# A change to a kernel

A Trainium2 kernel in raw Bass. Each change is traced through the code before it is run; then its result is given, and at the end why.

## The inputs

From the reference program:

~~~python
kernel_name = 'mk_decoder_postln_d1_seqx_r8_7a4528'
~~~

The reference program's inputs, by name, type and shape:

~~~text
x: float32 [4, 256, 512]
ctx_4096: float32 [4, 1601, 512]
L0_attn_wq: float32 [512, 6144]
L0_attn_wkv: float32 [512, 8256]
L0_attn_wo: float32 [4096, 512]
L0_xattn_Wq: float32 [512, 512]
L0_xattn_bq: float32 [512]
L0_xattn_Wk: float32 [512, 512]
L0_xattn_bk: float32 [512]
L0_ffn_w_gate: float32 [256, 512]
L0_ffn_s_wgate: float32 [256]
L0_ffn_w_up: float32 [256, 512]
L0_ffn_s_wup: float32 [256]
L0_ffn_w_down: float32 [512, 256]
L0_ffn_s_wdown: float32 [512]
L0_ffn_inv_gate: float32 [512]
L0_ffn_inv_up: float32 [512]
L0_ffn_inv_inter: float32 [256]
~~~

## The kernel

This version passes the check below. Parts that the changes do not touch are left out, as marked.

~~~python
from contextlib import ExitStack
import concourse.bass as bass
from concourse import mybir
ALU = mybir.AluOpType
ACT = mybir.ActivationFunctionType
F32 = mybir.dt.float32
F32R = mybir.dt.float32r
BF16 = mybir.dt.bfloat16
I32 = mybir.dt.int32
AX_X = mybir.AxisListType.X
P = 128
B, S, D = 4, 256, 512
# ... lines 13 to 27 left out
FNT = 13
# ... lines 29 to 58 left out
FFN_PIECES = 6
# ... lines 60 to 74 left out
def build(nc, x_rows, x_cols, w_stream, xa_wq, xa_wk, xa_bq, xa_bk, f_cols, f_rows, ffn_w, ffn_rows, ident_in, out):
    ctx = ExitStack()
    with ctx:
# ... lines 78 to 259 left out
        def landed_count(b, k):
            slot = k % RAW
            ffn = pieces_in(FNT + FFN_PIECES, slot) - pieces_in(FNT, slot)
            if type(b) is int and b == 0 and k < FNT:
                ffn = 0
            return 16 * pieces_in(PER_B, slot) * b + 16 * ((W_PIECES + FT_PIECES) // RAW + ffn + k // RAW + 1)
# ... lines 266 to 277 left out
        def _(sp):
# ... lines 279 to 302 left out
            def context(b, last):
# ... lines 304 to 310 left out
                for k in range(FNT if last else PER_B):
# ... lines 312 to 320 left out
                    elif first and k < FNT + RAW:
                        sp.wait_ge(w_lo, N2 + FNT - FFN_PIECES + last_of(FNT + FFN_PIECES, k % RAW) - FNT + 1)
                    elif k >= RAW:
# ... lines 324 to 337 left out
        def _(pool):
# ... lines 339 to 358 left out
            def smoothed(f, t):
# ... lines 360 to 363 left out
                elif type(f) is int and f == B - 1:
                    n, _, _ = g_use(f - 1, 4)
                    pool.wait_ge(g_mm, n + 1)
                elif type(f) is int and f == 0:
# ... lines 368 to 392 left out
        def _(act):
# ... lines 394 to 459 left out
                        first_columns(range(*early[s]), 0 if s < 12 else 12)
            with act.Fori(0, NG - 1) as g:
                group(g, False)
            group(NG - 1, True)
            def fetch(b, ks):
                for k in ks:
                    if k < FNT:
                        act.wait_ge(b_mm, B_USES * b + (2 * (k // DC) + 2))
                    elif k >= 16:
                        act.wait_ge(pv_x, PV_GROUPS * b + NT * (f_piece(k) // 4 + 1))
                    else:
                        act.wait_ge(b_mm, B_USES * b + 2 * FTC)
                    high2(f_dst(k), k % RAW, landed_count(b, k))
            def ffn_weights(a, z):
                for i in range(a, z):
                    slot = (FNT + i) % RAW
                    high2(ffn_dst(i), slot, 16 * ((W_PIECES + FT_PIECES) // RAW + (FNT + i) // RAW + 1))
            def transposed(f, t):
                for w in range(2):
                    n, _, g = g_use(f, 3 * t + w)
                    act.wait_ge(g_mm, n + 1)
                    nc.scalar.activation(qt8[:, w, :, :].rearrange("p c t -> p (c t)"), pj[g][:, :], ACT.Identity,
                                         bias=neg_magic).then_inc(g_free[g], 1)
            def transposed_inner(f, t):
                n, _, g = g_use(f, 6 + 2 * t)
                act.wait_ge(g_mm, n + 1)
                nc.scalar.activation(qit[:, :, :].rearrange("p c t -> p (c t)"), pj[g][:, 0:2 * P],
                                     ACT.Identity, bias=neg_magic).then_inc(g_free[g], 1)
            def exp_gate(f, t):
                act.wait_ge(gate_done, NT * f + (t + 1))
                nc.scalar.activation(silu[t], gate[t], ACT.Exp, scale=-1.0).then_inc(e_done, 1)
            def x1_high(b):
                for t in range(NT):
                    act.wait_ge(xq_mm, 4 * b + (t + 1))
                    nc.scalar.copy(x1t[:, 0, :, t * P:(t + 1) * P],
                                   ob[t][:, :].rearrange("p (c t) -> p c t", c=DC)).then_inc(x1t_hi, 1)
            def query_high(b, j):
                act.wait_ge(xq_mm, 4 * b + (3 + j))
                for o in range(2):
                    c = 2 * j + o
                    ins = nc.scalar.activation(qpt[:, 0, c, :], ob[j][:, o * S:(o + 1) * S], ACT.Identity,
                                               bias=qbias[:, c:c + 1])
                ins.then_inc(qp_hi, 1)
            def score_out(b, c, t):
                u = 2 * c + t
                w = min(FTW, CTX - c * FTW)
                if c == 0:
                    act.wait_ge(c_done, NT * b + (t + 1))
                act.wait_ge(b_mm, B_USES * b + (u + 1))
                nc.scalar.activation(xs[:, t, c * FTW:c * FTW + w], bx[u % 4][:, 0:w], ACT.Identity,
                                     bias=cb[:, t:t + 1]).then_inc(s_out, 1)
            def exp_scores(b, t):
                act.wait_ge(xb_done, NT * b + (t + 1))
                nc.scalar.activation(xs[:, t, 0:CTX], xs[:, t, 0:CTX], ACT.Exp, bias=xbias[:, t:t + 1],
                                     scale=XSCALE, accum_out=xsum[:, t:t + 1]).then_inc(x_exp, 1)
            def probs_high(b, k, tail):
                u = 2 * FTC + k
                w = P * (4 if tile_group(k, tail)[0] < PVG - 1 else 1)
                act.wait_ge(b_mm, B_USES * b + (u + 1))
                if not (type(b) is int and b == 0 and k < 2):
                    act.wait_ge(pv_x, PV_GROUPS * b + (k - 1))
                nc.scalar.copy(ptx[:, k % 2, 0, 0:w], bx[u % 4][:, 0:w]).then_inc(ptx_hi, 1)
            def x2_norm(b, t, tail=False):
                act.wait_ge(n_done, b + 1 + (t if tail else 0))
                nc.scalar.activation(x_bf[t], x2[:, t, :], ACT.Identity, bias=shift2[:, t:t + 1],
                                     scale=nt[:, B, 4, t:t + 1]).then_inc(xb_read, 1)
                act.wait_ge(xb_read, NT * b + (t + 1))
                nc.scalar.activation(x2[:, t, :], x2[:, t, :], ACT.Identity, bias=shift2[:, t:t + 1],
                                     scale=nt[:, B, 4, t:t + 1]).then_inc(x2_done, 1)
            def store(f):
                act.wait_ge(y_done, NT * f + NT)
                act.dma_start(out[f], acc[:, :, :].rearrange("p (b t) d -> p b t d", b=B)[:, f])\
                   .then_inc(out_done, 16)
            def round_(b, attend, ahead, ffn):
                f = b - 1
                start = type(b) is int and b == 0
                if ahead:
                    x1_high(b + 1)
                if attend:
                    score_out(b, 1, 0)
# ... lines 540 to 555 stand in the diff
                    score_out(b, 3, 1)
                if ahead:
                    query_high(b + 1, 0)
                if ffn:
# ... lines 560 to 577 stand in the diff
                if ffn:
                    transposed_inner(f, 0)
                if attend:
                    if start:
                        ffn_weights(2, 4)
                    elif ahead:
                        fetch(b, range(13, 15))
                    probs_high(b, 3, not ahead)
                    if start:
                        ffn_weights(4, 6)
                    elif ahead:
                        fetch(b, range(15, 17))
                    probs_high(b, 4, not ahead)
                    if start:
                        fetch(b, range(13, 16))
                    elif ahead:
                        fetch(b, range(17, 19))
                    probs_high(b, 5, not ahead)
                if ffn:
                    transposed_inner(f, 1)
                if attend:
                    if start:
                        fetch(b, range(16, 19))
                    if ahead:
                        fetch(b, range(19, 21))
                    probs_high(b, 6, not ahead)
                    if ahead:
                        fetch(b, range(21, 23))
                    probs_high(b, 7, not ahead)
                    if ahead:
                        fetch(b, range(23, 29))
                        for t in range(NT):
                            score_out(b + 1, 0, t)
                        for t in range(NT):
# ... lines 612 to 618 stand in the diff
            first_columns(range(14, 16), 20)
            query_high(0, 0)
            query_high(0, 1)
            act.wait_ge(set_up, 2)
            for t in range(NT):
                score_out(0, 0, t)
            round_(0, True, True, False)
            with act.Fori(1, B - 1) as b:
                round_(b, True, True, True)
            round_(B - 1, True, False, True)
            round_(B, False, False, True)
        @block.vector
        def _(dve):
            dve.wait_ge(c_in, 16 * 3)
            for w, bias in enumerate((bkc, bqc)):
                for c in range(DC):
                    nc.vector.tensor_copy(bkb[:, w, c, :], bias[:, c:c + 1].to_broadcast([P, P])).then_inc(b_rep, 1)
            dve.wait_ge(mask_set, 2)
            for c in range(DC):
                dve.wait_ge(x_hi, c + 1)
                nc.vector.tensor_tensor(xt(1)[:, c, :], qkt[:, c // 2, c % 2, :], xt(0)[:, c, :].bitcast(F32),
                                        ALU.subtract).then_inc(x_lo, 1)
            for c in range(DC):
                dve.wait_ge(a_hi, c + 1)
                nc.vector.tensor_tensor(amat[:, 1, c, :], bank[2 + c][:, :], amat[:, 0, c, :].bitcast(F32),
                                        ALU.subtract).then_inc(a_out, 1)
            dve.wait_ge(a_mm, DC + 1)
            nc.vector.tensor_copy(u_row[:, :], bank[6][:, :]).then_inc(a_out, 1)
            dve.wait_ge(a_mm, DC + 2)
            nc.vector.tensor_copy(small[:, 40:45], bank[7][:, 0:DC + 1]).then_inc(a_out, 1)
            def group(g, last):
                plan = numbered(last)
                for s in range(SLOTS + 1):
                    if s > 0:
                        for k, e in plan[s - 1]:
                            if e[0] == "o":
                                dve.wait_ge(proj, IT_BLOCKS * g + (PRE_BLOCKS + k + 1))
                                if s == 25:
                                    dve.wait_ge(acc_in, 16)
                                nc.vector.tensor_tensor(acc[:, e[1], :], acc[:, e[1], :], pj[k % 2][:, :],
                                                        ALU.add).then_inc(acc_out, 1)
                    i = s - 3
                    if 0 <= i < UNITS:
                        h, b = i // B, i % B
                        dst = at[:, :, h, b * S:(b + 1) * S]
                        dve.wait_ge(at_hi, UNITS * g + (i + 1))
                        nc.vector.tensor_tensor(dst[:, 1, :], ob[i % 2][:, 0:S], dst[:, 0, :].bitcast(F32),
                                                ALU.subtract).then_inc(at_lo, 1)
                    i = s
                    if i < UNITS:
                        n = UNITS * g + (i + 1)
                        sck = sc[i % 2][:, 0:4 * P].rearrange("p (j k) -> p j k", k=2 * P)
                        dve.wait_ge(s_mm, n)
                        for a in (0, 2 * P):
                            ins = nc.vector.tensor_tensor(sc[i % 2][:, a:a + P], sc[i % 2][:, a:a + P], mask[:, :],
                                                          ALU.add)
                        ins.then_inc(masked, 1)
                        dve.wait_ge(masked, n)
                        nc.vector.reduce_max(nmax[:, i % 4, 0:1], sc[i % 2][:, 0:P], AX_X)
                        nc.vector.reduce_max(nmax[:, i % 4, 1:2], sc[i % 2][:, P:3 * P], AX_X).then_inc(maxed, 1)
                        dve.wait_ge(maxed, n)
                        nc.vector.tensor_scalar(nbias[:, i % 4, :], nmax[:, i % 4, :], -SCALE, None,
                                                ALU.mult).then_inc(biased, 1)
                        dve.wait_ge(exped, n)
                        nc.vector.reciprocal(rinv[:, i % 4, :], rsum[:, i % 4, :]).then_inc(inverted, 1)
                        dve.wait_ge(inverted, n)
                        for q in range(NT):
                            a, z = (0, P) if q == 0 else (P, 3 * P)
                            ins = nc.vector.tensor_scalar(prob[:, i % 4, a:z], prob[:, i % 4, a:z],
                                                          rinv[:, i % 4, q:q + 1], None, ALU.mult)
                        ins.then_inc(normed, 1)
                    if last and s == 18:
                        dve.wait_ge(acc_out, TT * (NG - 1) + 6)
                        first_norm(0)
                    if last and s == 19:
                        nc.vector.memset(neg_magic, -MAGIC).then_inc(set_up, 1)
                        nc.vector.memset(xs[:, :, CTX:SW], 0.0).then_inc(set_up, 1)
                        dve.wait_ge(acc_out, TT * NG)
            att, ffn_ = Chain(dve, a_step), Chain(dve, f_step)
            def measure(ch, place, t, src):
# ... lines 699 to 745 left out
            def quant_tile(f, t):
                for w in range(2):
                    dve.wait_ge(smooth, 2 * NT * f + (2 * t + w + 1))
                    q = quantise(ffn_, xq[:, w, :], col[:, 50:51], qsc[:, t, w, 0:1], qsc[:, t, w, 1:2])
                    if w == 0:
                        ffn_.step(q)
                q.then_inc(q_done, 1)
            def gate_up(f, t):
                n, _, g = g_use(f, 2 + 3 * t)
                dve.wait_ge(g_mm, n + 1)
                nc.vector.scalar_tensor_tensor(gate[t], pj[g][:, 0:FI], qsc[:, t, 0, 0:1], s_gu[:, 0, :], ALU.mult,
                                               ALU.mult).then_inc(gate_done, 1)
                nc.vector.scalar_tensor_tensor(up[t], pj[g][:, FI:2 * FI], qsc[:, t, 1, 0:1], s_gu[:, 1, :], ALU.mult,
                                               ALU.mult).then_inc(g_free[g], 1)
            def sigmoid(f, t):
                dve.wait_ge(e_done, NT * f + (t + 1))
                y = silu[t]
                ffn_.step(nc.vector.tensor_scalar(y, y, 1.0, None, ALU.add))
                ffn_.settle()
                ffn_.step(nc.vector.reciprocal(y, y))
# ... lines 766 to 797 left out
                spread(att, b, slice(0, NT))
                if b == 0:
                    for t, row in enumerate(rows):
                        att.step(norm(x1[:, t, :], row, b, t))
                for t, row in enumerate(rows):
                    norm(row, row, b, t).then_inc(x1_done, 1)
            def constants(b):
                if type(b) is int and b == 0:
                    att.settle()
                else:
                    dve.wait_ge(x1_rows, 16 * b)
                for t in range(NT):
                    att.step(nc.vector.scalar_tensor_tensor(junk[:, :], x1[:, t, :], 1.0, u_row[:, :], ALU.mult,
                                                            ALU.mult, accum_out=cb[:, t:t + 1]))
                    att.settle()
                for t in range(NT):
                    nc.vector.tensor_scalar(cb[:, t:t + 1], cb[:, t:t + 1], bqbk, None, ALU.add).then_inc(c_done, 1)
            def x1_low(b):
                for t in range(NT):
                    dve.wait_ge(x1t_hi, NT * b + (t + 1))
                    dst = x1t[:, :, :, t * P:(t + 1) * P]
                    nc.vector.tensor_tensor(dst[:, 1, :, :], ob[t][:, :].rearrange("p (c t) -> p c t", c=DC),
                                            dst[:, 0, :, :].bitcast(F32), ALU.subtract).then_inc(o_free[t], 1)
            def query_low(b, j):
                dve.wait_ge(qp_hi, 2 * b + (j + 1))
                for o in range(2):
                    c = 2 * j + o
                    ins = nc.vector.scalar_tensor_tensor(qpt[:, 1, c, :], ob[j][:, o * S:(o + 1) * S],
                                                         qbias[:, c:c + 1], qpt[:, 0, c, :].bitcast(F32),
                                                         ALU.add, ALU.subtract)
                    if o == 0:
                        att.step(ins)
                ins.then_inc(o_free[j], 1)
            def chunk_max(b, c, t):
                w = min(FTW, CTX - c * FTW)
                dve.wait_ge(s_out, 2 * FTC * b + (2 * c + t + 1))
                att.step(nc.vector.reduce_max(mx[:, t, c:c + 1], xs[:, t, c * FTW:c * FTW + w], AX_X))
            def row_max(t):
                att.settle()
                att.step(nc.vector.reduce_max(mxa[:, t:t + 1], mx[:, t, :], AX_X))
                att.settle()
                nc.vector.tensor_scalar(xbias[:, t:t + 1], mxa[:, t:t + 1], -XSCALE, None,
                                        ALU.mult).then_inc(xb_done, 1)
            def probs_low(b, k, tail):
                u = 2 * FTC + k
                w = P * (4 if tile_group(k, tail)[0] < PVG - 1 else 1)
                dve.wait_ge(ptx_hi, PV_GROUPS * b + (k + 1))
                nc.vector.tensor_tensor(ptx[:, k % 2, 1, 0:w], bx[u % 4][:, 0:w],
                                        ptx[:, k % 2, 0, 0:w].bitcast(F32), ALU.subtract).then_inc(ptx_lo, 1)
            def attended(b, t, tail):
                dve.wait_ge(x_exp, NT * b + (t + 1))
                att.step(nc.vector.reciprocal(xinv[:, t:t + 1], xsum[:, t:t + 1]))
                att.settle()
                ffn_.settle()
                dve.wait_ge(pv_x, PV_GROUPS * b + (PVG * (t + 1) if tail else PV_GROUPS - NT + t + 1))
                nc.vector.scalar_tensor_tensor(x2[:, t, :], ob[t][:, :], xinv[:, t:t + 1], acc[:, NT * b + t, :],
                                               ALU.mult, ALU.add).then_inc(o_free[t], 1)
                dve.wait_ge(o_free[t], o_count(b, 1 if tail else 3))
                measure(ffn_, B, t, x2[:, t, :])
            def x2_shift(a, z):
                nc.vector.scalar_tensor_tensor(shift2[:, a:z], mv[:, B, a:z, 0], -1.0, nt[:, B, 4, a:z],
                                               ALU.mult, ALU.mult).then_inc(n_done, 1)
            def y_norm(f, tail):
                for t in range(NT):
                    norm(acc[:, NT * f + t, :], y_rows(tail)[:, t, :], B, NT + t).then_inc(y_done, 1)
            A_PER, F_PER = 16, 63
            def round_(b, attend, ahead, ffn, a_base, f_base):
                f = b - 1
                att.start(a_base)
                ffn_.start(f_base)
                if type(b) is int and b == 0:
                    first_norm(2)
                if ffn and attend:
                    quant_tile(f, 0)
                if ahead:
                    x1_low(b + 1)
                if attend:
                    chunk_max(b, 0, 0)
                    chunk_max(b, 0, 1)
                    chunk_max(b, 1, 0)
# ... lines 878 to 890 stand in the diff
                        row_max(t)
# ... lines 892 to 898 stand in the diff
                if ffn:
                    quant_inner(f, 0)
                    gate_up(f, 1)
                if attend:
                    probs_low(b, 1, not ahead)
                if ahead:
                    query_low(b + 1, 1)
                if ffn:
                    sigmoid(f, 1)
                    inner_tile(f, 1)
                if attend:
                    probs_low(b, 2, not ahead)
                if attend:
                    probs_low(b, 3, not ahead)
                if ffn:
                    quant_inner(f, 1)
                if attend:
                    probs_low(b, 4, not ahead)
                if ffn:
                    residual_tile(f, 0, ahead)
                if ahead:
                    constants(b + 1)
                if attend:
                    probs_low(b, 5, not ahead)
                if ffn:
                    measure_y(f, 0, ahead)
                if attend and not ahead:
                    attended(b, 0, True)
                    spread(ffn_, B, slice(0, 1))
                    x2_shift(0, 1)
                if attend:
# ... lines 930 to 938 stand in the diff
                        spread(ffn_, B, slice(1, 2 * NT))
                        x2_shift(1, NT)
                    else:
                        attended(b, 0, False)
                        attended(b, 1, False)
                        spread(ffn_, B, slice(0, 2 * NT if ffn else NT))
# ... lines 945 to 951 stand in the diff
            att.start(0)
            group(NG - 1, True)
            x1_low(0)
            constants(0)
            query_low(0, 0)
            query_low(0, 1)
            first_norm(1)
            start = att.n
            round_(0, True, True, False, start, 0)
            a0, f0 = start + att.n, ffn_.n
            with dve.Fori(1, B - 1) as b:
                round_(b, True, True, True, A_PER * b + (a0 - A_PER), F_PER * b + (f0 - F_PER))
            assert (att.n, ffn_.n) == (A_PER, F_PER), (att.n, ffn_.n)
            round_(B - 1, True, False, True, a0 + 2 * A_PER, f0 + 2 * F_PER)
            f3 = f0 + 2 * F_PER + ffn_.n
            round_(B, False, False, True, 0, f3)
        @block.tensor
        def _(pe):
            def three(out_, lhs, rhs, steps, start=True, stop=True):
                n = len(steps) * 3
                k = 0
                for st in steps:
                    for a, b in ((0, 0), (0, 1), (1, 0)):
                        ins = nc.tensor.matmul(out_, lhs(a, st), rhs(b, st), start=start and k == 0,
                                               stop=stop and k == n - 1)
                        k += 1
                return ins
            wqn, wkn = v[:, 0:4, :], v[:, 4:8, :]
            for k in range(DC):
                pe.wait_ge(ab_in[k], 32)
                for c in range(DC):
                    ins = nc.tensor.matmul(bank[2 + c][:, :], wqn[:, k, c * P:(c + 1) * P], wkn[:, k, :],
                                           start=k == 0, stop=k == DC - 1)
                    if k == DC - 1:
                        ins.then_inc(a_mm, 1)
            pe.wait_ge(b_rep, 2 * DC)
            for k in range(DC):
                ins = nc.tensor.matmul(bank[6][:, :], bkb[:, 0, k, :], wqn[:, k, :], start=k == 0, stop=k == DC - 1)
            ins.then_inc(a_mm, 1)
            for c in range(DC):
                for k in range(DC):
                    nc.tensor.matmul(bank[7][:, c:c + 1], wkn[:, k, c * P:(c + 1) * P], bqc[:, k:k + 1],
                                     start=k == 0, stop=k == DC - 1)
            for k in range(DC):
                ins = nc.tensor.matmul(bank[7][:, DC:DC + 1], bkb[:, 1, k, :], bkc[:, k:k + 1],
                                       start=k == 0, stop=k == DC - 1)
            ins.then_inc(a_mm, 1)
            def project(e, out_):
                if e[0] == "qk":
                    h, j = e[1], e[2]
                    a = (j // 2) * HALF
                    return three(out_, lambda p_, c: qkw[:, p_, h % 2, j % 2, c * P:(c + 1) * P],
                                 lambda p_, c: xt(p_)[:, c, a:a + HALF], range(DC))
                if e[0] == "v":
                    return three(out_, lambda p_, c: xt(p_)[:, c, e[1] * P:(e[1] + 1) * P],
                                 lambda p_, c: wv(p_)[:, c, :], range(DC))
                return three(out_, lambda p_, h: at[:, p_, h, e[1] * P:(e[1] + 1) * P],
                             lambda p_, h: wo(p_)[:, h, :], range(HG))
            def free_count(n):
                return n
            pe.wait_ge(x_lo, DC)
            for k in range(PRE_BLOCKS):
                if k >= 2:
                    pe.wait_ge(qkv_out, k - 1)
                if k == 0:
                    pe.wait_ge(w_lo, 1)
                if k == 1:
                    pe.wait_ge(w_lo, 2)
                if k == 4:
                    pe.wait_ge(w_lo, 6)
                project(("qk", 0, k) if k < 4 else ("v", k - 4), pj[k % 2][:, :]).then_inc(proj, 1)
            pe.wait_ge(a_out, DC + 2)
            def group(g, last, first):
                plan = numbered(last)
                for s in range(SLOTS):
                    i = s - 2
                    if 0 <= i < UNITS:
                        n = UNITS * g
                        pe.wait_ge(normed, n + (i + 1))
                        if i >= 2 or not first:
# ... lines 1032 to 1047 left out
                    for k, e in plan[s]:
# ... lines 1049 to 1063 left out
                        elif e[0] == "v":
# ... lines 1065 to 1115 left out
            def scores(b, c, t):
# ... lines 1117 to 1123 left out
                elif not first:
# ... lines 1125 to 1179 left out
            def attend_rows(b, k, ahead):
# ... lines 1181 to 1187 left out
                elif t == 0:
# ... lines 1189 to 1194 left out
            def round_(b, attend, ahead, ffn):
                f = b - 1
                if attend:
# ... lines 1198 to 1203 left out
                if attend:
                    scores(b, 2, 0)
                    scores(b, 2, 1)
                if ffn:
# ... lines 1208 to 1210 left out
                if attend and not ahead:
                    scores(b, 3, 0)
                if ffn:
# ... lines 1214 to 1216 left out
                if attend:
                    scores(b, 3, 1)
                if ffn:
# ... lines 1220 to 1222 left out
                if attend:
                    transpose_p(b, 0, not ahead)
                if ffn:
                    products(f, 1)
                if attend:
# ... lines 1228 to 1230 left out
                for k in range(PV_GROUPS):
                    if ffn and k in rest:
                        rest[k]()
                    if attend:
# ... lines 1235 to 1302 left out
~~~

## The check

Each version is built for the chip and then run in the instruction-level simulator with its race detector on. The run must end, and the outputs must be finite and agree with the reference within bounds. A version can fail by a data race, a semaphore race, a deadlock, NaN or inf, wrong values, a read of memory that it has not written, or a refusal by the build. The simulator fills memory that was never written with NaN and refuses most reads of bytes that still belong to an earlier tile.

## Change 1, to the kernel above

~~~diff
--- before.py
+++ after.py
@@ -540,16 +540,17 @@
                     fetch(b, range(0, 2))
                     score_out(b, 1, 1)
                     score_out(b, 2, 0)
-                    fetch(b, range(2, 4))
+                    fetch(b, range(2, 5 if start else 4))
                     score_out(b, 2, 1)
                 if ffn:
                     transposed(f, 0)
                 if not attend:
                     x2_norm(f, 1, True)
-                if attend:
-                    fetch(b, range(4, 6))
+                    store(f - 1)
+                if attend:
+                    fetch(b, range(5, 8) if start else range(4, 6))
                     score_out(b, 3, 0)
-                    fetch(b, range(6, 7))
+                    fetch(b, range(8, 9) if start else range(6, 7))
                 if ffn:
                     exp_gate(f, 0)
                 if attend:
@@ -560,18 +561,19 @@
                     transposed(f, 1)
                 if attend:
                     exp_scores(b, 0)
-                    fetch(b, range(7, 8))
+                    fetch(b, range(9, 11) if start else range(7, 8))
                     exp_scores(b, 1)
-                    fetch(b, range(8, 9))
+                    if not start:
+                        fetch(b, range(8, 9))
                     probs_high(b, 0, not ahead)
-                    fetch(b, range(9, 10))
+                    fetch(b, range(11, 12) if start else range(9, 10))
                     probs_high(b, 1, not ahead)
                 if ahead:
                     query_high(b + 1, 1)
                 if ffn:
                     exp_gate(f, 1)
                 if attend:
-                    fetch(b, range(10, 13))
+                    fetch(b, range(12, 13) if start else range(10, 13))
                     if start:
                         ffn_weights(0, 2)
                     probs_high(b, 2, not ahead)
@@ -612,7 +614,7 @@
                             x2_norm(b, t)
                     else:
                         x2_norm(b, 0, True)
-                if ffn:
+                if ffn and (ahead or not attend):
                     store(f)
             first_columns(range(12, 14), 20)
             x1_high(0)
@@ -878,13 +880,18 @@
                     chunk_max(b, 1, 1)
                 if type(b) is int and b == 0:
                     first_norm(3)
-                if ffn:
+                if ffn and not attend:
+                    gate_up(f, 0)
+                    sigmoid(f, 0)
+                    quant_tile(f, 1)
+                    y_norm(f - 1, True)
+                elif ffn:
                     quant_tile(f, 1)
                 if attend:
                     chunk_max(b, 2, 0)
                     chunk_max(b, 2, 1)
-                if ffn:
-                    gate_up(f, 0)
+                    if ffn:
+                        gate_up(f, 0)
                 if attend:
                     for t in range(NT):
                         chunk_max(b, 3, t)
@@ -892,7 +899,8 @@
                 if ahead:
                     query_low(b + 1, 0)
                 if ffn:
-                    sigmoid(f, 0)
+                    if attend:
+                        sigmoid(f, 0)
                     inner_tile(f, 0)
                 if attend:
                     probs_low(b, 0, not ahead)
@@ -930,9 +938,11 @@
                     probs_low(b, 6, not ahead)
                 if ffn:
                     residual_tile(f, 1, ahead)
+                if attend:
+                    probs_low(b, 7, not ahead)
+                if ffn:
                     measure_y(f, 1, ahead)
                 if attend:
-                    probs_low(b, 7, not ahead)
                     if not ahead:
                         quant_tile(b, 0)
                         attended(b, 1, True)
@@ -945,7 +955,7 @@
                         x2_shift(0, NT)
                 else:
                     spread(ffn_, B, slice(NT, 2 * NT))
-                if ffn:
+                if ffn and (ahead or not attend):
                     y_norm(f, not ahead)
             with dve.Fori(0, NG - 1) as g:
                 group(g, False)
~~~

### Trace

1. The diff, hunk by hunk.
 - ACT `round_`, b = 0: prefetch pieces 2..12 move earlier between the `score_out`, `exp_scores` and `probs_high` calls. This touches `high2`, `f_dst(k)`, raw slots `k % RAW` and waits on `b_mm`.
 - ACT `round_`, `not attend`: `store(f - 1)` is added after `x2_norm(f, 1, True)`. It waits on `y_done`, issues the DMA from `acc` to `out`, and increments `out_done`.
 - ACT, end of round: `store(f)` is now under `if ffn and (ahead or not attend)`.
 - DVE, `ffn and not attend`: the order becomes `gate_up(f, 0)`, `sigmoid(f, 0)`, `quant_tile(f, 1)`, `y_norm(f - 1, True)`.
 - DVE: `gate_up(f, 0)` moves under `if attend`, and the later `sigmoid(f, 0)` is guarded by `attend`.
 - DVE: `probs_low(b, 7, ...)` moves ahead of `measure_y(f, 1, ahead)`.
 - DVE, end of round: `y_norm(f, not ahead)` gets the same guard as `store(f)`.

2. Prefetch in round 0. The old piece order was 0,1 / 2,3 / 4,5 / 6 / 7 / 8 / 9 / 10..12. The new order is 0,1 / 2..4 / 5..7 / 8 / 9,10 / 11 / 12. Each piece from 0 to 12 still appears once, ascending, and `ffn_weights(0, 2)` still follows piece 12. For b ≥ 1, `start` is false, so the old ranges stand: 2..3, 4..5, 6, 7, 8, 9, 10..12.

3. Could an earlier `fetch` block ACT before a `score_out` that the PE needs? The wait is `act.wait_ge(b_mm, B_USES * b + (2 * (k // DC) + 2))`, and DC = D/P = 4.
 - Piece 4 needs `b_mm` ≥ 4, meaning units u = 0..3. It sits after `score_out(0, 2, 0)` (u = 4), which already waited for 5.
 - Pieces 5..7 need 4, and `score_out(b, 2, 1)` before them waited for 6.
 - Piece 8 needs 6, and `score_out(b, 3, 0)` (u = 6) waited for 7.
 - Pieces 9 to 11 need 6.
 - Piece 12 needs 8, the last score unit, which `score_out(b, 3, 1)` already waited for.

 On `b_mm`, every one of these is met on arrival. The destination guard travels with each call, so no fetch overwrites a chunk still being read. The other wait, `landed_count`, depends on SP's stream and on `w_lo` from the Pool side; those lines are left out. The order of pieces is unchanged, so the counts keep their meaning.

4. `probs_low(b, 7, ...)` before `measure_y(f, 1, ahead)`. `probs_low` waits on `ptx_hi` ≥ 8b+8 if PV_GROUPS is 8 and increments `ptx_lo`; it makes no `Chain` step. ACT reaches `probs_high(b, 7, ...)` without a wait on `measure_y` in the printed part of the round. The step counts of `ffn_` and `att` in the loop body are unchanged, so the assertion `(A_PER, F_PER)` is not disturbed. `residual_tile` still comes before `measure_y`. This closes on the printed lines.

5. Which rounds run the moved tail code? The calls are `round_(0, True, True, False)`, the loop for b = 1 and 2 with all True, `round_(3, True, False, True)`, and `round_(4, False, False, True)`.
 - Rounds 1 and 2: `ahead` is True, so `y_norm(0)` and `y_norm(1)` run, each with two `y_done` increments. `y_done` reaches 4, and `store(0)` and `store(1)` wait for 2 and 4.
 - Round 3: `ahead` is False and `attend` is True, so `(ahead or not attend)` is False. Neither `y_norm(2)` nor `store(2)` runs, and `y_done` stays 4.
 - Round 4: f = 3, so `store(f - 1)` is `store(2)` and `y_norm(f - 1, True)` is `y_norm(2)`. At the end, `store(3)` and `y_norm(3)` run.

 Each row block is stored exactly once, so the bookkeeping closes. The placement within round 4 remains open.

6. ACT queue in round 4, in order:
 - `transposed(3, 0)`
 - `x2_norm(3, 1, True)`
 - `store(2)`, whose first line is `act.wait_ge(y_done, NT * f + NT)` = 2·2+2 = 6
 - `exp_gate(3, 0)`, the next `if ffn:` after the skipped `attend` block; it waits on `gate_done` ≥ 7 and increments `e_done`.

7. DVE queue in round 4, in order:
 - `gate_up(3, 0)`, which waits on `g_mm` and then increments `gate_done` to 7
 - `sigmoid(3, 0)`, whose first line is `dve.wait_ge(e_done, NT * f + (t + 1))` = 2·3+0+1 = 7
 - `quant_tile(3, 1)`
 - `y_norm(2, True)`, whose two `norm(...)` calls end in `.then_inc(y_done, 1)` and take `y_done` from 4 to 6.

8. Can `e_done` reach 7 without ACT passing `store(2)`? `exp_gate` increments it once per (f, t). Rounds 1, 2 and 3 give f = 0, 1, 2 with t = 0 and 1, which is 6 in all. The seventh increment is `exp_gate(3, 0)`. The end of round 3 on ACT has `x2_norm(b, 0, True)` but no `exp_gate`. The baseline `NT * f` in the passing wait agrees with six prior increments. So 7 comes only from the instruction after `store(2)` on ACT.

9. Can `y_done` reach 6 without DVE passing `sigmoid(3, 0)`? The only printed increments are in `y_norm`, and only two calls have finished by then, for a count of 4. The count `NT * f + NT` fits exactly one increment per row tile. `y_norm(2)` sits behind `sigmoid` on the same DVE stream.

10. Could ACT run past the blocked wait? `act.wait_ge` is in ACT's own instruction stream. The Trainium skill gives each engine its own stream and describes the ScalarE and VectorE queues as strict FIFO, so `exp_gate(3, 0)` cannot start while its stream stands at the wait in `store`. The same holds for `y_norm(2)` behind `sigmoid` on VectorE.

 This gives a cycle: ACT `store(2)` needs `y_done` 6 from DVE `y_norm(2)`, which stands behind `sigmoid(3, 0)`, which needs `e_done` 7 from ACT `exp_gate(3, 0)`, which stands behind `store(2)`. PE, Pool and SP increment neither semaphore in any printed line.

11. Remaining place: lifetime of `y_rows(True)` and of the statistics `mv[:, B, NT + t]` across the start of round 4, where ACT's `x2_norm` writes `x_bf[1]` and `x2[:, 1]`, and DVE writes `gate`, `up` and `xq`. The definition of `y_rows` is left out, so an alias cannot be judged. `y_norm(2)` never issues in round 4, so such an access would not be reached anyway.

12. Weighing. The prefetch move and the `probs_low` move close on their counts. The tail move makes a two-engine wait cycle with fixed values (4 against 6, 6 against 7), independent of timing. Rounds 0 to 3 keep the waits that order their printed accesses, so no earlier fault is seen. The forecast is that the run stops in `round_(B, False, False, True)` with ACT in `store(2)` and DVE in `sigmoid(3, 0)`.

Verdict before the run: it deadlocks (chance of passing: 3 in 100).

### Result

The version deadlocked.

~~~text
DeadlockException: Deadlock detected!
simulate(): machine quiescent with 25 timeline(s) still parked — deadlock:
  core 0 I-2270: parked on SemWait { wait: SyncWait { sync_type: semaphore, id: 171, ant_name: Some("y_done"), wait_mode: sem_ge_imm, wait_value: Some(6), wait_reg: None }, receive_overhead_ns: 4 }
  core 0 I-3879: parked on SemWait { wait: SyncWait { sync_type: semaphore, id: 169, ant_name: Some("e_done"), wait_mode: sem_ge_imm, wait_value: Some(7), wait_reg: None }, receive_overhead_ns: 7 }
  core 0 I-7329: parked on SemWait { wait: SyncWait { sync_type: semaphore, id: 167, ant_name: Some("q_done"), wait_mode: sem_ge_imm, wait_value: Some(8), wait_reg: None }, receive_overhead_ns: 29 }
[cut]
~~~

## Trying a fix

Steps 6 to 10 found this: ACT is parked on `y_done` 6 in `store(2)`, DVE on `e_done` 7 in `sigmoid(3, 0)`; `q_done` 8 likely follows behind `sigmoid`. The store must follow `exp_gate(f, 0)`; after `transposed(f, 1)` keeps DVE's new order.

~~~diff
--- before.py
+++ after.py
@@ -547,5 +547,4 @@
                 if not attend:
                     x2_norm(f, 1, True)
-                    store(f - 1)
                 if attend:
                     fetch(b, range(5, 8) if start else range(4, 6))
@@ -560,4 +559,6 @@
                 if ffn:
                     transposed(f, 1)
+                    if not attend:
+                        store(f - 1)
                 if attend:
                     exp_scores(b, 0)
~~~

`exp_gate(3, 0)` now raises `e_done` to 7 before ACT waits for `y_done` 6, so DVE can pass `sigmoid`, `quant_tile(3, 1)` and `y_norm(2, True)`. No semaphore count changes. The remaining risk is hidden: `y_rows(True)` might share bytes with `gate`, `up` or `silu`, which round 4 writes before the deferred `y_norm`. Left-out waits around the round 0 prefetch are a smaller risk. Chance of passing: 77 in 100.

The patched version passed the check.

The pass confirms that the tail with the later store ends and gives right values; the patched version was not run on a chip. The patch cures the fault and gives up only the store's place ahead of `exp_gate(f, 0)` and `transposed(f, 1)`. "The store must follow `exp_gate(f, 0)`" is too strong: moving `y_norm(f - 1, True)` ahead of `sigmoid(f, 0)` on DVE would also break the cycle (not run). No run tested the prefetch or `probs_low` move alone.

## Why change 1 failed

The rule comes from the code: each engine runs its own stream in order, and here each wait's only source lies behind the other's wait. In the kernel before the change, `y_norm(f)` and `store(f)` ended the same round, after its `exp_gate` calls. A chip would hang too, since the Trainium skill gives every engine its own instruction stream and synchronises them only through semaphores (not run).

The trace in hindsight. The forecast before the first run was right, and steps 6 to 10 decided it. Step 1 says "prefetch pieces 2..12 move earlier", but pieces 2, 3, 5 and 12 keep their places, and only 4 and 6 to 11 move. The patched version keeps the prefetch and `probs_low` moves, so the doubts of steps 3 and 4 end in a simulator pass, and so does the `y_rows` alias question of step 11. Those steps touched left-out lines: SP's stream and `w_lo`, the value of `PV_GROUPS`, and `y_rows`.

To carry over. When a store and the computation feeding it are deferred into a later round, list the streams of the engines involved for that round and check that neither the producer nor an instruction ahead of it in its stream waits, directly or through another engine, for something that stands behind the store's wait.
